# A change to a kernel

A Trainium2 kernel in raw Bass. Each change is traced through the code before it is run; then its result is given, and at the end why.

## The inputs

From the reference program:

~~~python
kernel_name = 'mk_macaron_d1_jaxref_r8_71fec9'
~~~

The reference program's inputs, by name, type and shape:

~~~text
L0_attn_x: float32 [4, 1024, 128]
L0_attn_norm1_scale: float32 [128]
L0_attn_norm2_scale: float32 [128]
L0_attn_Wq: float32 [128, 128]
L0_attn_bq: float32 [128]
L0_attn_Wk: float32 [128, 128]
L0_attn_bk: float32 [128]
L0_attn_Wv: float32 [128, 128]
L0_attn_bv: float32 [128]
L0_attn_Wg: float32 [128, 128]
L0_attn_bg: float32 [128]
L0_attn_Wo: float32 [128, 128]
L0_attn_bo: float32 [128]
L0_attn_router_W: float32 [128, 8]
L0_attn_router_b: float32 [8]
L0_attn_W1: float32 [8, 128, 512]
L0_attn_b1: float32 [8, 512]
L0_attn_W2: float32 [8, 512, 128]
L0_attn_b2: float32 [8, 128]
L0_ffn_router_w: float32 [16, 128]
L0_ffn_gate_up_w: float32 [16, 128, 256]
L0_ffn_down_w: float32 [16, 128, 128]
L0_ffn_shared_gate_w: float32 [256, 128]
L0_ffn_shared_up_w: float32 [256, 128]
L0_ffn_shared_down_w: float32 [128, 256]
~~~

## The kernel

This version passes the check below. Parts that the changes do not touch are left out, as marked.

~~~python
from contextlib import ExitStack
import numpy as np
import concourse.bass as bass
from concourse import mybir
P = 128
D = 128
BATCH = 4
SEQ_TILES = 8
TILES = BATCH * SEQ_TILES
TOKENS = TILES * P
LN_EPS = 1e-5
FFN_EXPERTS = 16
FFN_HID = 128
SHARED = 256
FFN_TILES = 2 * TOKENS // P + FFN_EXPERTS - 1
PAIRS = (FFN_TILES + 1) // 2
MOE_EXPERTS = 8
MOE_HID = 512
HID_CHUNKS = MOE_HID // P
CAPACITY = int(1.25 * (TOKENS / MOE_EXPERTS))
CAP_TILES = CAPACITY // P
MOE_TILES = MOE_EXPERTS * CAP_TILES
MOE_ROWS = MOE_TILES * P
assert CAP_TILES * P == CAPACITY
HEADS = 16
# ... lines 26 to 32 stand in the diff
F32 = mybir.dt.float32
# ... lines 34 to 39 left out
CONST_WIDTHS = dict(
    ident=P, rev=FFN_EXPERTS, minus_half=2 * BATCH, with_eps=2 * BATCH,
# ... lines 42 to 83 left out
    def __init__(self, eng, done):
        self.eng, self.done, self.n = eng, done, 0
# ... lines 86 to 89 left out
class Scope:
    sems = []
    def __init__(self, nc, tag):
        self.nc, self.tag, self.stack = nc, tag, ExitStack()
    def __enter__(self):
        return self
    def __exit__(self, *a):
        self.stack.close()
    def sb(self, name, shape, dt=F32):
        return self.stack.enter_context(self.nc.sbuf_tensor(f"{self.tag}_{name}", shape, dt))
    def ps(self, name, shape=(P, 512), dt=F32):
        return self.stack.enter_context(self.nc.psum_tensor(f"{self.tag}_{name}", list(shape), dt))
    def sem(self, name):
        Scope.sems.append(self.nc.alloc_semaphore(f"{self.tag}_{name}"))
        return Scope.sems[-1]
def free_semaphores(nc):
    nc.clear_and_free_semaphores(Scope.sems)
    Scope.sems = []
# ... lines 108 to 111 left out
def load_first(sp, core, w, x):
    x_steps = x.rearrange("b (j p) d -> j p b d", p=P)
    sp.dma_start(core.x[:, :, 0, :], x_steps[0]).then_inc(core.x_loaded[0], 16)
    sp.dma_start(core.const[:, 0:CONST_FIRST], w["const"][:, 0:CONST_FIRST]).then_inc(core.const_loaded, 16)
    sp.dma_start(core.x[:, :, 1, :], x_steps[1]).then_inc(core.x_loaded[1], 16)
    for dst, src in (
        (core.shared_gate[:], w["shared_gate"]),
        (core.shared_up[:], w["shared_up"]),
        (core.ffn_router[:], w["ffn_router"]),
        (core.shared_down[:], w["shared_down"].rearrange("(h s) c -> s h c", s=P)),
    ):
        sp.dma_start(dst, src).then_inc(core.shared_loaded, 16)
    for j in range(2, SEQ_TILES):
        sp.dma_start(core.x[:, :, j, :], x_steps[j]).then_inc(core.x_loaded[j], 16)
    sp.dma_start(core.const16[:], w["const16"]).then_inc(core.rank_loaded, 16)
    sp.dma_start(core.const[:, CONST_FIRST:], w["const"][:, CONST_FIRST:]).then_inc(core.rank_loaded, 16)
def load_rest(sp, core, w):
# ... lines 129 to 137 left out
    for dst, src in (
# ... lines 139 to 143 left out
        (core.moe_router[:], w["moe_router"]),
# ... lines 145 to 150 stand in the diff
        sp.dma_start(core.w2[:, e, :, :], w["w2"][e].rearrange("(k p) c -> p k c", p=P)).then_inc(core.moe_loaded, 16)
def statistics(nc, link, vec, x, stats, mean_var, ready):
    for b in range(BATCH):
        last = nc.vector.bn_stats(stats[:, b, :], x[:, b, :])
    link(last)
    for b in range(BATCH):
        last = nc.vector.bn_aggr(mean_var[:, b, :], stats[:, b, :])
    last.then_inc(ready, 1)
def top_two(nc, link, values, rev, one_hots, tops, scratch):
    same, first = scratch
    shape = list(values.shape)
    by_row = lambda ap: ap.unsqueeze(len(shape) - 1).to_broadcast(shape)
    rank = rev
    while len(rank.shape) < len(shape):
        rank = rank.unsqueeze(1)
    rank = rank.to_broadcast(shape)
    for k in range(2):
        link(nc.vector.tensor_reduce(tops[k], values, axis=AX, op=ALU.max))
        link(nc.vector.tensor_tensor(same, values, by_row(tops[k]), ALU.is_equal))
        link(nc.vector.tensor_tensor(same, same, rank, ALU.mult))
        link(nc.vector.tensor_reduce(first, same, axis=AX, op=ALU.max))
# ... lines 172 to 175 left out
    def __init__(self, s, rows, back_slot, gates, depth=2):
        self.rows, self.back_slot, self.gates, self.depth = rows, back_slot, gates, depth
        self.got = [s.sb(f"back{k}", [P, 2, BATCH, D]) for k in range(depth)]
        self.arrived = [s.sem(f"back_arrived{k}") for k in range(depth)]
        self.started = 0
        self.used, self.half = s.sem("back_used"), s.sem("back_half")
# ... lines 182 to 201 left out
class PairRows:
    def __init__(self, s, rows, gates, depth):
        self.steps = rows[0:2 * TOKENS, :].rearrange("(k b j p) d -> j p (k b) d", p=P, j=SEQ_TILES, k=2)
        self.gates, self.depth = gates, depth
        self.got = [s.sb(f"pair{k}", [P, 2, BATCH, D]) for k in range(depth)]
        self.arrived = [s.sem(f"pair_arrived{k}") for k in range(depth)]
        self.used, self.half = s.sem("pair_used"), s.sem("pair_half")
    def load(self, sp, j):
        if j >= self.depth:
            sp.wait_ge(self.used, j - self.depth + 1)
        sp.dma_start(self.got[j % self.depth][:].rearrange("p k b d -> p (k b) d"), self.steps[j]
                     ).then_inc(self.arrived[j % self.depth], 16)
    def add(self, nc, vec, x, j):
# ... lines 215 to 222 left out
def shared_down_of(nc, core, hid, down_ps):
    for b in range(BATCH):
        for h in range(2):
# ... lines 226 to 259 stand in the diff
                load(sp)
# ... lines 261 to 338 stand in the diff
                top_two(nc, link, logits[:, :, here, :], core.c("rev"),
# ... lines 340 to 360 stand in the diff
            def turn(j):
                pe.wait_ge(norm_ready, j + 1)
# ... lines 363 to 408 stand in the diff
    with Scope(nc, tag) as s, nc.Block(no_gpsimd_drain=True) as block:
        both = s.sb("both", [P, experts, TILES], F16)
        upto = s.sb("upto", [P, experts, TILES])
# ... lines 412 to 425 left out
        token = core.const16[:, P + P * HOT + (TILES if capacity else 0):][:, 0:TILES]
        repeated = lambda ap, n: ap.unsqueeze(1).to_broadcast([P, n, HOT])
        whose = s.sb("whose", [P, 1])
# ... lines 429 to 439 stand in the diff
        by_expert = lambda ap: ap.rearrange("p t e -> p e t")
        flat = lambda ap: ap.rearrange("p e t -> p (e t)")
        @block.sync
        def _(sp):
            if load:
                load(sp)
        if capacity is None:
# ... lines 447 to 452 stand in the diff
            pool.tensor_tensor(picked[1][:], pick[1], place[:].rearrange("p e t -> p t e"), ALU.mult).then_inc(pool_picked, 1)
# ... lines 454 to 472 stand in the diff
                nc.vector.tensor_scalar(core.gates[:], tanh[:], 0.25, 0.25, ALU.mult, ALU.add)
# ... lines 474 to 486 left out
                nc.vector.tensor_scalar(base[0:tiles, :], ends[0:tiles, :], core.c("part")[0:tiles, :], None,
                                        ALU.is_le, ALU.add, accum_out=whose[0:tiles, :]).then_inc(whose_ready, 1)
# ... lines 489 to 505 left out
            for g in range(groups):
# ... lines 507 to 510 left out
                nc.vector.tensor_tensor(hi_hot[g % 2][:], numbers[:, 0:tiles, :], repeated(hi16[:, here], tiles), ALU.is_equal
                                        ).then_inc(hi_hot_ready, 1)
                nc.vector.tensor_tensor(lo_hot[g % 2][:], numbers, repeated(lo16[:, here], P), ALU.is_equal)
# ... lines 514 to 523 stand in the diff
                nc.vector.tensor_scalar(core.expert_ids[:], whose_ps[0:1, 0:tiles], float(experts - 1), None, ALU.min)
            vec.wait_ge(tokens_done, 1)
            if capacity is None:
                nc.vector.tensor_scalar(core.gather_id[:, 0:tiles], token_ps[:, 0:tiles], float(ID_SHIFT), None, ALU.add)
            else:
# ... lines 529 to 533 left out
                nc.vector.tensor_scalar(second[:], second[:], 0.0, float(TOKENS), ALU.not_equal, ALU.mult)
                link(nc.vector.scalar_tensor_tensor(taken[:], taken[:], 0.0, core.c("empty_row"), ALU.is_equal, ALU.mult))
                link(nc.vector.tensor_tensor(target[:], target[:], second[:], ALU.add))
# ... lines 537 to 559 stand in the diff
                    n = g * HOT + u
                    of_second = capacity is not None and n >= TILES
                    last = nc.tensor.matmul((second_ps if of_second else token_ps)[:, 0:tiles], lo_hot[g % 2][:, :, u], token_hot[g % 2][:, :, u],
# ... lines 563 to 576 stand in the diff
        rows = [s.sb(f"rows{k}", [P, 2, D]) for k in range(ring)]
        rows_t = [s.sb(f"rows_t{k}", [P, 2 * P]) for k in range(2)]
        gate = [s.sb(f"gate{k}", [P, 2, FFN_HID]) for k in range(2)]
# ... lines 580 to 586 stand in the diff
        arrived = [s.sem(f"arrived{k}") for k in range(ring)]
        stored = [s.sem(f"stored{k}") for k in range(2)]
        turned, turn_copied, gu_done, silu_done, hid_ready = (
# ... lines 590 to 595 stand in the diff
            bias_parts = s.sb("bias_parts", [1, 3, BIAS_COLS], BF16)
            split_step, bias_split, bias_stored = s.sem("split_step"), s.sem("bias_split"), s.sem("bias_stored")
# ... lines 598 to 609 left out
        def _(pe):
            expert = {}
            pe.wait_ge(core.experts_loaded, 16 * 2)
            for i in range(PAIRS + 3):
                if i < PAIRS:
                    pe.wait_ge(arrived[i % ring], 32 * (i // ring) + 16 * width(i))
                    for h in range(width(i)):
                        last = nc.tensor.transpose(t_ps[i % 2][:, h * P:(h + 1) * P], rows[i % ring][:, h, :], core.c("ident"))
                    last.then_inc(turned, 1)
                q = i - 1
                if 0 <= q < PAIRS:
                    for h in range(width(q)):
                        expert[2 * q + h] = pe.value_load(
                            core.expert_ids[0:1, 2 * q + h:2 * q + h + 1], min_val=0, max_val=FFN_EXPERTS - 1)
                    pe.wait_ge(turn_copied, q + 1)
# ... lines 625 to 632 left out
                        last = nc.tensor.transpose(ht_ps[q % 2][:, h * P:(h + 1) * P], hid[q % 2][:, h, :], core.c("ident"))
                    last.then_inc(hid_turned, 1)
                q = i - 3
                if 0 <= q < PAIRS:
# ... lines 637 to 639 left out
                    for h in range(width(q)):
# ... lines 641 to 646 stand in the diff
                if i < PAIRS:
                    act.wait_ge(turned, i + 1)
                    if i >= 2:
                        act.wait_ge(gu_done, i - 1)
                    nc.scalar.activation(rows_t[i % 2][:, 0:width(i) * P], t_ps[i % 2][:, 0:width(i) * P], ACT.Copy).then_inc(turn_copied, 1)
                q = i - 1
                if 0 <= q < PAIRS:
                    act.wait_ge(gu_done, q + 1)
                    if q >= 2:
                        act.wait_ge(hid_ready, q - 1)
                    nc.scalar.activation(gate[q % 2][:, 0:width(q), :], gu_ps[q % 2][:, 0:width(q), 0:FFN_HID], ACT.Silu).then_inc(silu_done, 1)
# ... lines 658 to 665 left out
        def _(vec):
# ... lines 667 to 674 left out
            for i in range(PAIRS + 2):
                q = i - 1
                if 0 <= q < PAIRS:
# ... lines 678 to 680 left out
                    nc.vector.tensor_tensor(hid[q % 2][:, 0:width(q), :], gate[q % 2][:, 0:width(q), :],
                                            gu_ps[q % 2][:, 0:width(q), FFN_HID:], ALU.mult).then_inc(hid_ready, 1)
                q = i - 2
                if 0 <= q < PAIRS:
                    vec.wait_ge(hid_turned, q + 1)
# ... lines 686 to 691 stand in the diff
                sp.wait_ge(bias_split, 1)
                for k in range(3):
                    sp.dma_start(core.bias3[k:k + 1, :], bias_parts[:, k, :]).then_inc(bias_stored, 16)
                for k in range(4):
                    sp.dma_start(core.moe_pairs[k * TOKENS // 2:(k + 1) * TOKENS // 2, :].rearrange("(a p) d -> p a d", p=P),
                                 core.zero[:].unsqueeze(1).to_broadcast([P, TILES // 2, D])).then_inc(bias_stored, 16)
# ... lines 698 to 703 left out
class Ring:
    def __init__(self, s, name, plan):
        self.banks = [s.ps(f"{name}{k}") for k in range(2)]
        self.filled = [s.sem(f"{name}_filled{k}") for k in range(2)]
        self.emptied = [s.sem(f"{name}_emptied{k}") for k in range(2)]
        self.at = {use: divmod(n, 2) for n, use in enumerate(plan)}
    def bank(self, *use):
        return self.banks[self.at[use][1]]
    def claim(self, pe, *use):
        turn, k = self.at[use]
# ... lines 714 to 717 left out
    def await_filled(self, eng, *use):
        turn, k = self.at[use]
        eng.wait_ge(self.filled[k], turn + 1)
    def empty(self, ins, *use):
        ins.then_inc(self.emptied[self.at[use][1]], 1)
# ... lines 723 to 729 stand in the diff
    within = lambda j: 0 <= j < S
# ... lines 731 to 735 left out
    with Scope(nc, tag) as s, nc.Block(no_gpsimd_drain=True) as block:
        back = Returned(s, *combine, depth=3)
        stats = s.sb("stats", [P, BATCH, 6])
        mean_var = s.sb("mean_var", [P, BATCH, 2])
        neg_mean, sd = (s.sb(n, [P, BATCH]) for n in ("neg_mean", "sd"))
# ... lines 741 to 743 left out
        offset = [s.sb(f"offset{k}", [P, BATCH]) for k in range(2)]
# ... lines 745 to 765 left out
        same = s.sb("same", [P, BATCH, S, MOE_EXPERTS])
# ... lines 767 to 770 left out
        ring = Ring(s, "ring", plan())
# ... lines 772 to 778 left out
        sig = {n: s.sem(n) for n in names}
        r2_stored = [s.sem(f"r2_stored{k}") for k in range(2)]
        rows = core.moe_rows.rearrange("(b j p) d -> j p b d", p=P, j=S)
        four = lambda ap: ap.rearrange("p (a c) n -> p a c n", c=2)
        kv = kv_ps[:, :, 0:2 * (D + 1)].rearrange("p a (c n) -> p a c n", n=D + 1)
# ... lines 784 to 789 stand in the diff
            for k in range(2):
                sp.wait_ge(r2_stored[k], 16 * (S // 2))
# ... lines 792 to 942 left out
            def measure(j):
                for b in range(BATCH):
                    last = nc.vector.bn_stats(stats[:, b, :], core.x[:, b, j, :])
                link(last)
                for b in range(BATCH):
                    last = nc.vector.bn_aggr(mean_var[:, b, :], stats[:, b, :])
                link(last)
                if j >= 1:
                    vec.wait_ge(sig["rms1_ready"], j)
                nc.vector.tensor_scalar(neg_mean[:], mean_var[:, :, 0], -1.0, None, ALU.mult)
                nc.vector.tensor_tensor(var_pair[j % 2][:], spread(mean_var[:, :, 1], 2, inner=False),
                                        core.c("with_eps").rearrange("p (k b) -> p k b", k=2), ALU.add).then_inc(sig["stats_ready"], 1)
# ... lines 955 to 1029 left out
            def turn(what, j, src):
                ring.claim(pe, what, j)
                for b in range(BATCH):
                    last = nc.tensor.transpose(ring.bank(what, j)[:, b * P:(b + 1) * P], src(b), core.c("ident"))
                ring.fill(last, what, j)
# ... lines 1035 to 1108 left out
                        last = nc.tensor.matmul(ring.bank("logits", i - 3)[:, b * MOE_EXPERTS:(b + 1) * MOE_EXPERTS],
                                                r2_t[:, b * P:(b + 1) * P], core.moe_router[:], start=True, stop=True)
# ... lines 1111 to 1124 left out
    with Scope(nc, tag) as s, nc.Block(no_gpsimd_drain=True) as block:
        rows = [s.sb(f"rows{k}", [P, CAP_TILES, D]) for k in range(2)]
        rows_t = [s.sb(f"rows_t{k}", [P, CAPACITY]) for k in range(2)]
        hid = [s.sb(f"hid{k}", [P, HID_CHUNKS, CAPACITY]) for k in range(2)]
        out = [s.sb(f"out{k}", [P, CAP_TILES, D]) for k in range(2)]
        t_ps = [s.ps(f"t_ps{k}") for k in range(2)]
# ... lines 1131 to 1133 left out
        stored = [s.sem(f"stored{k}") for k in range(2)]
        turned, turn_copied, hid_done, gelu_done, out_done, out_copied = (
            s.sem(n) for n in ("turned", "turn_copied", "hid_done", "gelu_done", "out_done", "out_copied"))
        units = [(c, h) for h in range(2) for c in range(HID_CHUNKS)]
# ... lines 1138 to 1168 left out
            def turn(e):
                for k, (lo, hi) in enumerate(parts):
                    pe.wait_ge(arrived[e % 2][k], 16 * (hi - lo) * (e // 2 + 1))
                    if e >= 1:
                        pe.wait_ge(turn_copied, 2 * (e - 1) + k + 1)
                    for t in range(lo, hi):
                        last = nc.tensor.transpose(t_ps[k][:, (t - lo) * P:(t - lo + 1) * P], rows[e % 2][:, t, :], core.c("ident"))
                    last.then_inc(turned, 1)
# ... lines 1177 to 1213 left out
            def copy_turned(e):
                for k, (lo, hi) in enumerate(parts):
                    vec.wait_ge(turned, 2 * e + k + 1)
                    if e >= 2 and k == 0:
                        vec.wait_ge(hid_done, len(units) * (e - 1))
                    nc.vector.tensor_scalar(rows_t[e % 2][:, lo * P:hi * P], t_ps[k][:, 0:(hi - lo) * P], core.norm2[:], None, ALU.mult
                                            ).then_inc(turn_copied, 1)
# ... lines 1221 to 1233 left out
    with Scope(nc, tag) as s, nc.Block(no_gpsimd_drain=True) as block:
        back = Returned(s, *combine)
        gate = s.sb("gate", [P, 2, BATCH * P])
        hid = [s.sb(f"hid{k}", [P, 2, BATCH * P]) for k in range(2)]
        gate_ps = [s.ps(f"gate_ps{k}") for k in range(2)]
        up_ps = [s.ps(f"up_ps{k}") for k in range(2)]
        down_ps = [s.ps(f"down_ps{k}") for k in range(2)]
        gate_done, up_done, silu_done, hid_ready, down_done, shared_added = (
            s.sem(n) for n in ("gate_done", "up_done", "silu_done", "hid_ready", "down_done", "shared_added"))
# ... lines 1243 to 1256 left out
            def hidden(j):
                for h in range(2):
                    vec.wait_ge(silu_done, 2 * j + h + 1)
                    vec.wait_ge(up_done, 2 * j + h + 1)
                    if h == 0 and j >= 2:
                        vec.wait_ge(down_done, j - 1)
                    nc.vector.tensor_tensor(hid[j % 2][:, h, :], gate[:, h, :], up_ps[h][:], ALU.mult).then_inc(hid_ready, 1)
# ... lines 1264 to 1298 left out
def allocate(nc, stack):
    core = Core()
    def sb(name, shape, dt=F32):
        return stack.enter_context(nc.sbuf_tensor(f"core_{name}", shape, dt))
    core.x = sb("x", [P, BATCH, SEQ_TILES, D])
    core.a1 = sb("a1", [P, BATCH, SEQ_TILES, D])
    core.norm_t = core.a1[:].rearrange("p b j d -> p (b j d)").rearrange("p (j n) -> p j n", j=SEQ_TILES)
    core.const = sb("const", [P, CONST_COLS])
    core.gate_up = sb("gate_up", [P, FFN_EXPERTS, 2 * FFN_HID])
    core.down = sb("down", [P, FFN_EXPERTS, D])
    core.ffn_router = sb("ffn_router", [P, FFN_EXPERTS])
    core.shared_gate = sb("shared_gate", [P, SHARED])
    core.shared_up = sb("shared_up", [P, SHARED])
    core.shared_down = sb("shared_down", [P, 2, D])
    core.qkvg = sb("qkvg", [P, 4, D])
    core.wo = sb("wo", [P, D])
    core.norm1 = sb("norm1", [P, 1])
    core.norm2 = sb("norm2", [P, 1])
# ... lines 1317 to 1324 stand in the diff
    core.zero = sb("zero", [P, D])
# ... lines 1326 to 1332 stand in the diff
    core.moe_gates = sb("moe_gates", [P, 2, TILES])
    core.back_slot = sb("back_slot", [P, 2, TILES], I32)
    core.gather_id = sb("gather_id", [P, 2 * PAIRS], I32)
    core.scatter_id = sb("scatter_id", [P, MOE_TILES], I32)
    core.expert_ids = sb("expert_ids", [1, 2 * PAIRS], I32)
    core.pick = [core.pick_all[:, k, :].rearrange("p (t e) -> p t e", e=FFN_EXPERTS) for k in range(2)]
    core.moe_pick = [core.pick_all[:, k, 0:TILES * MOE_EXPERTS].rearrange("p (t e) -> p t e", e=MOE_EXPERTS) for k in range(2)]
    core.c = lambda name: core.const[:, CONST_AT[name][0]:CONST_AT[name][1]]
    core.norm_rows = nc.dram_tensor("norm_rows", [TOKENS, D], F32, kind="Internal").ap()
    core.ffn_out_rows = nc.dram_tensor("ffn_out_rows", [FFN_TILES * P, D], F32, kind="Internal").ap()
    core.moe_rows = nc.dram_tensor("moe_rows", [TOKENS, D], F32, kind="Internal").ap()
    core.moe_pairs = nc.dram_tensor("moe_pairs", [2 * TOKENS + MOE_ROWS, D], F32, kind="Internal").ap()
    return core
def add_semaphores(nc, core, stack):
    sem = lambda name: stack.enter_context(nc.semaphore(f"core_{name}"))
    core.x_loaded = [sem(f"x_loaded{j}") for j in range(SEQ_TILES)]
    core.const_loaded, core.shared_loaded, core.rank_loaded = sem("const_loaded"), sem("shared_loaded"), sem("rank_loaded")
    core.experts_loaded, core.bias_loaded = sem("experts_loaded"), sem("bias_loaded")
    core.attention_loaded, core.moe_loaded = sem("attention_loaded"), sem("moe_loaded")
    core.out_stored = sem("out_stored")
def build(nc, w, x, out):
    Scope.sems = []
    with ExitStack() as stack:
        core = allocate(nc, stack)
# ... lines 1357 to 1368 stand in the diff
        rank(nc, core, "rank3", core.pick, FFN_EXPERTS, 2 * PAIRS)
        ffn_experts(nc, core, "ffn3")
        ffn_last(nc, core, "last", ffn_back, out)
PLAIN = dict(
    wq="Wq", wk="Wk", wv="Wv", wg="Wg", wo="Wo", bq="bq", bk="bk", bv="bv", bg="bg", bo="bo",
    norm1="norm1_scale", norm2="norm2_scale", moe_router="router_W", router_bias="router_b",
    w1="W1", b1="b1", w2="W2", b2="b2",
# ... lines 1376 to 1401 left out
~~~

## The check

Each version is built for the chip and then run in the instruction-level simulator with its race detector on. The run must end, and the outputs must be finite and agree with the reference within bounds. A version can fail by a data race, a semaphore race, a deadlock, NaN or inf, wrong values, a read of memory that it has not written, or a refusal by the build. The simulator fills memory that was never written with NaN and refuses most reads of bytes that still belong to an earlier tile.

## Change 1, to the kernel above

~~~diff
--- before.py
+++ after.py
@@ -26,7 +26,7 @@
 DK = D // HEADS
 CHUNK = 64
 HOT = 8
-LATE = 2
+FRONT_UNITS, UNITS = 8, 2 * SEQ_TILES
 ATTENTION_AHEAD = (3, 5, 5, 7, 8, 8, 8, 8)
 BIAS_COLS = 5 * D + MOE_EXPERTS * D
 DEN_EPS = 1e-6
@@ -145,6 +145,7 @@
         (core.router_bias[:], w["router_bias"].rearrange("(a e) -> a e", a=1).to_broadcast([P, MOE_EXPERTS])),
     ):
         sp.dma_start(dst, src).then_inc(core.attention_loaded, 16)
+def load_moe(sp, core, w):
     sp.dma_start(core.b1[:], w["b1"]).then_inc(core.moe_loaded, 16)
     for e in range(MOE_EXPERTS):
         sp.dma_start(core.w1[:, e, :], w["w1"][e]).then_inc(core.moe_loaded, 16)
@@ -226,34 +227,49 @@
             last = nc.tensor.matmul(down_ps[:, b * D:(b + 1) * D], hid[:, h, b * P:(b + 1) * P],
                                     core.shared_down[:, h, :], start=(h == 0), stop=(h == 1))
     return last
-def ffn_front(nc, core, tag, combine=None, load=None):
-    shared_steps = 0 if combine else SEQ_TILES - LATE
-    lead = 1 if combine else 2
-    choices_after = {2: (0, 2), 4: (2, 5), 6: (5, 7), 7: (7, 8)} if combine else {1: (0, 2), 3: (2, 4), 7: (4, 8)}
+class SharedUnits:
+    def __init__(self, s, gate, up):
+        self.gate, self.up = gate, up
+        self.gate_ps = [s.ps(f"gate_ps{k}") for k in range(2)]
+        self.up_ps = [s.ps(f"up_ps{k}") for k in range(2)]
+        self.gate_done, self.up_done, self.kept = s.sem("unit_gate_done"), s.sem("unit_up_done"), s.sem("unit_kept")
+    def product(self, nc, pe, core, n, first):
+        j, h = divmod(n, 2)
+        if n - first >= 2:
+            pe.wait_ge(self.kept, n - first - 1)
+        nc.tensor.matmul(self.gate_ps[n % 2][:], core.shared_gate[:, h * P:(h + 1) * P], core.norm_t[:, j, :],
+                         start=True, stop=True).then_inc(self.gate_done, 1)
+        nc.tensor.matmul(self.up_ps[n % 2][:], core.shared_up[:, h * P:(h + 1) * P], core.norm_t[:, j, :],
+                         start=True, stop=True).then_inc(self.up_done, 1)
+    def keep(self, nc, act, n, first):
+        act.wait_ge(self.gate_done, n - first + 1)
+        nc.scalar.activation(self.gate[:, n, :], self.gate_ps[n % 2][:], ACT.Silu)
+        act.wait_ge(self.up_done, n - first + 1)
+        nc.scalar.activation(self.up[:, n, :], self.up_ps[n % 2][:], ACT.Copy).then_inc(self.kept, 1)
+def ffn_front(nc, core, tag, combine=None, load=None, shared=None):
+    S = SEQ_TILES
+    choices_after = {5: ((0, 4),), 7: ((4, 7), (7, 8))} if combine else {7: ((0, 3), (3, 6), (6, 8))}
+    units_after = {4: (0, 1), 5: (1, 2), 6: (2, 3), 7: (3, 4), 8: (4, FRONT_UNITS)} if shared else {}
+    ring = 3
     with Scope(nc, tag) as s, nc.Block(no_gpsimd_drain=True) as block:
-        norm = [s.sb(f"norm{k}", [P, BATCH, D]) for k in range(2)]
-        if shared_steps:
-            gate = s.sb("gate", [P, 2, BATCH * P])
-            hid = [s.sb(f"hid{k}", [P, 2, BATCH * P]) for k in range(2)]
-        stats = s.sb("stats", [P, BATCH, 6])
+        norm = [s.sb(f"norm{k}", [P, BATCH, D]) for k in range(ring)]
+        stats = [s.sb(f"stats{k}", [P, BATCH, 6]) for k in range(2)]
         mean_var = [s.sb(f"mean_var{k}", [P, BATCH, 2]) for k in range(2)]
-        var_eps = s.sb("var_eps", [P, BATCH])
+        var_eps, neg_mean = s.sb("var_eps", [P, BATCH]), s.sb("neg_mean", [P, BATCH])
         rstd = [s.sb(f"rstd{k}", [P, BATCH]) for k in range(2)]
-        logits = s.sb("logits", [P, BATCH, SEQ_TILES, FFN_EXPERTS])
-        same = s.sb("same", [P, BATCH, SEQ_TILES, FFN_EXPERTS])
-        first = s.sb("first", [P, BATCH, SEQ_TILES])
+        offset = [s.sb(f"offset{k}", [P, BATCH]) for k in range(2)]
+        logits = s.sb("logits", [P, BATCH, S, FFN_EXPERTS])
+        same = s.sb("same", [P, BATCH, S, FFN_EXPERTS])
+        first = s.sb("first", [P, BATCH, S])
         t_ps = [s.ps(f"t{k}") for k in range(2)]
-        logits_ps, down_ps = s.ps("logits_ps"), s.ps("down_ps")
-        gate_ps = [s.ps(f"gate_ps{k}") for k in range(2)]
-        up_ps = [s.ps(f"up_ps{k}") for k in range(2)]
-        stats_ready, rstd_ready, pool_step, vec_step = (s.sem(n) for n in ("stats_ready", "rstd_ready", "pool_step", "vec_step"))
+        logits_ps = [s.ps(f"logits_ps{k}") for k in range(2)]
+        units = SharedUnits(s, *shared) if shared else None
+        stats_ready, scale_ready, pool_step, vec_step = (s.sem(n) for n in ("stats_ready", "scale_ready", "pool_step", "vec_step"))
         norm_ready, turned, turn_copied, logits_done, logits_read = (
             s.sem(n) for n in ("norm_ready", "turned", "turn_copied", "logits_done", "logits_read"))
-        gate_done, up_done, silu_done, hid_ready, down_done, x_updated = (
-            s.sem(n) for n in ("gate_done", "up_done", "silu_done", "hid_ready", "down_done", "x_updated"))
-        stored = [s.sem(f"stored{k}") for k in range(2)]
+        stored = [s.sem(f"stored{k}") for k in range(ring)]
         back = PairRows(s, *combine, depth=4) if combine else None
-        rows = core.norm_rows.rearrange("(b j p) d -> j p b d", p=P, j=SEQ_TILES)
+        rows = core.norm_rows.rearrange("(b j p) d -> j p b d", p=P, j=S)
         @block.sync
         def _(sp):
             if load:
@@ -261,78 +277,69 @@
             if back:
                 for j in range(back.depth):
                     back.load(sp, j)
-            for j in range(SEQ_TILES):
-                if back and 1 <= j <= SEQ_TILES - back.depth:
+            for j in range(S):
+                if back and 1 <= j <= S - back.depth:
                     back.load(sp, j + back.depth - 1)
                 sp.wait_ge(norm_ready, j + 1)
-                sp.dma_start(rows[j], norm[j % 2][:]).then_inc(stored[j % 2], 16)
-            for k in range(2):
-                sp.wait_ge(stored[k], 16 * (SEQ_TILES // 2))
+                sp.dma_start(rows[j], norm[j % ring][:]).then_inc(stored[j % ring], 16)
+            for k in range(ring):
+                sp.wait_ge(stored[k], 16 * len(range(k, S, ring)))
         @block.gpsimd
         def _(pool):
             link = Linked(pool, pool_step)
             pool.wait_ge(core.const_loaded, 16)
-            for j in range(SEQ_TILES):
+            for j in range(S):
                 pool.wait_ge(stats_ready, j + 1)
+                pool.tensor_scalar(neg_mean[:], mean_var[j % 2][:, :, 0], -1.0, None, ALU.mult)
                 link(pool.tensor_scalar(var_eps[:], mean_var[j % 2][:, :, 1], LN_EPS, None, ALU.add))
                 if j >= 2:
                     pool.wait_ge(norm_ready, j - 1)
-                pool.tensor_tensor(rstd[j % 2][:], var_eps[:], core.c("minus_half")[:, 0:BATCH], ALU.pow).then_inc(rstd_ready, 1)
+                link(pool.tensor_tensor(rstd[j % 2][:], var_eps[:], core.c("minus_half")[:, 0:BATCH], ALU.pow))
+                pool.tensor_tensor(offset[j % 2][:], neg_mean[:], rstd[j % 2][:], ALU.mult).then_inc(scale_ready, 1)
+                pool.wait_ge(scale_ready, j + 1)
         @block.scalar
         def _(act):
+            def normalise(j):
+                act.wait_ge(scale_ready, j + 1)
+                if j >= ring:
+                    act.wait_ge(turned, j - ring + 1)
+                    act.wait_ge(stored[j % ring], 16 * (j // ring))
+                for b in range(BATCH):
+                    last = nc.scalar.activation(norm[j % ring][:, b, :], core.x[:, b, j, :], ACT.Identity,
+                                                bias=offset[j % 2][:, b:b + 1], scale=rstd[j % 2][:, b:b + 1])
+                last.then_inc(norm_ready, 1)
             def copy_turned(j):
                 act.wait_ge(turned, j + 1)
                 nc.scalar.activation(core.norm_t[:, j, :], t_ps[j % 2][:], ACT.Copy).then_inc(turn_copied, 1)
-            for i in range(-1, SEQ_TILES):
-                if lead == 2 and i + 1 < SEQ_TILES:
-                    copy_turned(i + 1)
-                if i >= 0:
-                    act.wait_ge(logits_done, i + 1)
-                    nc.scalar.activation(logits[:, :, i, :], logits_ps[:, 0:BATCH * FFN_EXPERTS].rearrange("p (b e) -> p b e", b=BATCH),
-                                         ACT.Copy).then_inc(logits_read, 1)
-                    for h in range(2 if i < shared_steps else 0):
-                        act.wait_ge(gate_done, 2 * i + h + 1)
-                        if i >= 1:
-                            act.wait_ge(hid_ready, 2 * (i - 1) + h + 1)
-                        nc.scalar.activation(gate[:, h, :], gate_ps[h][:], ACT.Silu).then_inc(silu_done, 1)
-                if lead == 1 and i + 1 < SEQ_TILES:
-                    copy_turned(i + 1)
-            if shared_steps:
-                for n in range(2 * LATE):
-                    act.wait_ge(gate_done, 2 * shared_steps + n + 1)
-                    nc.scalar.activation(core.late_gate[:, n, :], gate_ps[n % 2][:], ACT.Silu).then_inc(silu_done, 1)
+            def copy_logits(j):
+                act.wait_ge(logits_done, j + 1)
+                nc.scalar.activation(logits[:, :, j, :], logits_ps[j % 2][:, 0:BATCH * FFN_EXPERTS].rearrange("p (b e) -> p b e", b=BATCH),
+                                     ACT.Copy).then_inc(logits_read, 1)
+            for i in range(S + 2):
+                if i < S:
+                    normalise(i)
+                if 0 <= i - 1 < S:
+                    copy_turned(i - 1)
+                if 0 <= i - 2 < S:
+                    copy_logits(i - 2)
+                for n in range(*units_after.get(i - 1, (0, 0))):
+                    units.keep(nc, act, n, 0)
         @block.vector
         def _(vec):
             link = Linked(vec, vec_step)
+            if load:
+                nc.vector.memset(core.zero[:], 0.0)
+                nc.vector.memset(core.ones_bf[:], 1.0)
+                nc.vector.memset(core.ones16[:], 1.0)
             vec.wait_ge(core.const_loaded, 16)
-            def hidden(i, h):
-                vec.wait_ge(silu_done, 2 * i + h + 1)
-                vec.wait_ge(up_done, 2 * i + h + 1)
-                if h == 0 and i >= 2:
-                    vec.wait_ge(down_done, i - 1)
-                nc.vector.tensor_tensor(hid[i % 2][:, h, :], gate[:, h, :], up_ps[h][:], ALU.mult).then_inc(hid_ready, 1)
-            def update_x(q):
-                vec.wait_ge(down_done, q + 1)
-                xq = core.x[:, :, q, :]
-                nc.vector.scalar_tensor_tensor(
-                    xq, down_ps[:].rearrange("p (b d) -> p b d", d=D), 0.5, xq, ALU.mult, ALU.add
-                ).then_inc(x_updated, 1)
             def measure(j):
                 xj = core.x[:, :, j, :]
                 vec.wait_ge(core.x_loaded[j], 16)
                 if back:
                     back.add(nc, vec, xj, j)
-                statistics(nc, link, vec, xj, stats, mean_var[j % 2], stats_ready)
-            def normalise(j):
-                vec.wait_ge(rstd_ready, j + 1)
                 if j >= 2:
-                    vec.wait_ge(turned, j - 1)
-                    vec.wait_ge(stored[j % 2], 16 * (j // 2))
-                for b in range(BATCH):
-                    last = nc.vector.tensor_scalar(
-                        norm[j % 2][:, b, :], core.x[:, b, j, :], mean_var[j % 2][:, b, 0:1],
-                        rstd[j % 2][:, b:b + 1], ALU.subtract, ALU.mult)
-                last.then_inc(norm_ready, 1)
+                    vec.wait_ge(scale_ready, j - 1)
+                statistics(nc, link, vec, xj, stats[j % 2], mean_var[j % 2], stats_ready)
             def choose(begin, end):
                 here = slice(begin, end)
                 vec.wait_ge(logits_read, end)
@@ -340,21 +347,10 @@
                         [core.pick[k].rearrange("p (b j) e -> p b j e", b=BATCH)[:, :, here, :] for k in range(2)],
                         [core.tops[:, k, :].rearrange("p (b j) -> p b j", b=BATCH)[:, :, here] for k in range(2)],
                         (same[:, :, here, :], first[:, :, here]))
-            for i in range(-lead, max(SEQ_TILES, shared_steps + 2)):
-                if i == SEQ_TILES - 1:
-                    choose(*choices_after[i])
-                if 0 <= i - 2 < shared_steps:
-                    update_x(i - 2)
-                if i + lead < SEQ_TILES:
-                    measure(i + lead)
-                if 0 <= i < shared_steps:
-                    hidden(i, 0)
-                if i + lead < SEQ_TILES:
-                    normalise(i + lead)
-                if 0 <= i < shared_steps:
-                    hidden(i, 1)
-                if i in choices_after and i < SEQ_TILES - 1:
-                    choose(*choices_after[i])
+            for j in range(S):
+                measure(j)
+                for part in choices_after.get(j, ()):
+                    choose(*part)
         @block.tensor
         def _(pe):
             pe.wait_ge(core.const_loaded, 16)
@@ -363,46 +359,26 @@
                 if j >= 2:
                     pe.wait_ge(turn_copied, j - 1)
                 for b in range(BATCH):
-                    last = nc.tensor.transpose(t_ps[j % 2][:, b * P:(b + 1) * P], norm[j % 2][:, b, :], core.c("ident"))
+                    last = nc.tensor.transpose(t_ps[j % 2][:, b * P:(b + 1) * P], norm[j % ring][:, b, :], core.c("ident"))
                 last.then_inc(turned, 1)
-            def down(j):
-                pe.wait_ge(hid_ready, 2 * (j + 1))
-                if j >= 1:
-                    pe.wait_ge(x_updated, j)
-                shared_down_of(nc, core, hid[j % 2], down_ps).then_inc(down_done, 1)
-            for i in range(-1, SEQ_TILES):
-                if lead == 2 and i + 1 < SEQ_TILES:
-                    turn(i + 1)
-                if 0 <= i < SEQ_TILES:
-                    pe.wait_ge(turn_copied, i + 1)
-                    pe.wait_ge(core.shared_loaded, 16 * 4)
-                    if i >= 1:
-                        pe.wait_ge(logits_read, i)
-                    for b in range(BATCH):
-                        last = nc.tensor.matmul(
-                            logits_ps[:, b * FFN_EXPERTS:(b + 1) * FFN_EXPERTS], core.norm_t[:, i, b * P:(b + 1) * P],
-                            core.ffn_router[:], start=True, stop=True)
-                    last.then_inc(logits_done, 1)
-                    for h in range(2 if i < shared_steps else 0):
-                        if i >= 1:
-                            pe.wait_ge(silu_done, 2 * (i - 1) + h + 1)
-                        nc.tensor.matmul(gate_ps[h][:], core.shared_gate[:, h * P:(h + 1) * P], core.norm_t[:, i, :],
-                                         start=True, stop=True).then_inc(gate_done, 1)
-                        if i >= 1:
-                            pe.wait_ge(hid_ready, 2 * (i - 1) + h + 1)
-                        nc.tensor.matmul(up_ps[h][:], core.shared_up[:, h * P:(h + 1) * P], core.norm_t[:, i, :],
-                                         start=True, stop=True).then_inc(up_done, 1)
-                if 1 <= i < shared_steps:
-                    down(i - 1)
-                if lead == 1 and i + 1 < SEQ_TILES:
-                    turn(i + 1)
-            if shared_steps:
-                down(shared_steps - 1)
-                for n in range(2 * LATE):
-                    pe.wait_ge(silu_done, 2 * shared_steps + n - 1)
-                    nc.tensor.matmul(gate_ps[n % 2][:], core.shared_gate[:, n % 2 * P:(n % 2 + 1) * P],
-                                     core.norm_t[:, shared_steps + n // 2, :], start=True, stop=True).then_inc(gate_done, 1)
-def rank(nc, core, tag, pick, experts, tiles, capacity=None, load=None, late=()):
+            def route(j):
+                pe.wait_ge(turn_copied, j + 1)
+                pe.wait_ge(core.shared_loaded, 16 * 4)
+                if j >= 2:
+                    pe.wait_ge(logits_read, j - 1)
+                for b in range(BATCH):
+                    last = nc.tensor.matmul(
+                        logits_ps[j % 2][:, b * FFN_EXPERTS:(b + 1) * FFN_EXPERTS], core.norm_t[:, j, b * P:(b + 1) * P],
+                        core.ffn_router[:], start=True, stop=True)
+                last.then_inc(logits_done, 1)
+            for i in range(S + 1):
+                if i < S:
+                    turn(i)
+                if 0 <= i - 1 < S:
+                    route(i - 1)
+                for n in range(*units_after.get(i, (0, 0))):
+                    units.product(nc, pe, core, n, 0)
+def rank(nc, core, tag, pick, experts, tiles, capacity=None, load=None, shared=None):
     cells = experts * TILES
     choices = 2 * TILES
     groups = choices // HOT
@@ -429,11 +405,7 @@
         tanh = s.sb("tanh", [P, 2, TILES])
         behind_ps, total_ps, token_ps, whose_ps = (s.ps(n) for n in ("behind_ps", "total_ps", "token_ps", "whose_ps"))
         second_ps = s.ps("second_ps") if capacity else None
-        if late:
-            halves = [(j, h) for j in late for h in range(2)]
-            hid = s.sb("hid", [P, len(halves), BATCH * P])
-            up_ps, down_ps = [s.ps(f"up_ps{k}") for k in range(2)], s.ps("down_ps")
-            up_done, hid_ready, down_done, x_updated = (s.sem(n) for n in ("up_done", "hid_ready", "down_done", "x_updated"))
+        units = SharedUnits(s, *shared) if shared else None
         both_ready, counted, vec_step, hi_ready, hi_hot_ready, hot_ready, hot_used, tokens_done = (
             s.sem(n) for n in ("both_ready", "counted", "vec_step", "hi_ready", "hi_hot_ready", "hot_ready", "hot_used", "tokens_done"))
         whose_ready, whose_turned, tanh_done = (s.sem(n) for n in ("whose_ready", "whose_turned", "tanh_done"))
@@ -447,6 +419,8 @@
             @block.scalar
             def _(act):
                 nc.scalar.activation(tanh[:], core.tops[:], ACT.Tanh, scale=0.5).then_inc(tanh_done, 1)
+                for n in range(FRONT_UNITS, UNITS if shared else 0):
+                    units.keep(nc, act, n, FRONT_UNITS)
         @block.gpsimd
         def _(pool):
             pool.wait_ge(place_ready, 1)
@@ -454,19 +428,6 @@
         @block.vector
         def _(vec):
             link = Linked(vec, vec_step)
-            def hidden(n):
-                vec.wait_ge(up_done, n + 1)
-                nc.vector.tensor_tensor(hid[:, n, :], core.late_gate[:, n, :], up_ps[n % 2][:], ALU.mult).then_inc(hid_ready, 1)
-            def update_x(k):
-                vec.wait_ge(down_done, k + 1)
-                xj = core.x[:, :, late[k], :]
-                nc.vector.scalar_tensor_tensor(
-                    xj, down_ps[:].rearrange("p (b d) -> p b d", d=D), 0.5, xj, ALU.mult, ALU.add
-                ).then_inc(x_updated, 1)
-            if load:
-                nc.vector.memset(core.zero[:], 0.0)
-                nc.vector.memset(core.ones_bf[:], 1.0)
-                nc.vector.memset(core.ones16[:], 1.0)
             nc.vector.tensor_tensor(both[:], by_expert(pick[0]), by_expert(pick[1]), ALU.add).then_inc(both_ready, 1)
             if capacity is None:
                 vec.wait_ge(tanh_done, 1)
@@ -514,10 +475,6 @@
                 vec.wait_ge(hi_hot_ready, g + 1)
                 nc.vector.tensor_tensor(token_hot[g % 2][:], hi_hot[g % 2][:], repeated(token[:, t:t + HOT], tiles), ALU.mult
                                         ).then_inc(hot_ready, 1)
-                if g < 2 * len(late):
-                    hidden(g)
-                if 0 <= g - 3 and (g - 3) % 2 == 0 and (g - 3) // 2 < len(late):
-                    update_x((g - 3) // 2)
             if capacity is None:
                 nc.vector.tensor_copy(core.back_slot[:], slot[:])
                 vec.wait_ge(whose_turned, 1)
@@ -537,23 +494,19 @@
                 nc.vector.tensor_tensor(core.scatter_id[:, 0:tiles], target[:], taken[:], ALU.add)
         @block.tensor
         def _(pe):
-            def up_of(n):
-                j, h = halves[n]
-                if n >= 2:
-                    pe.wait_ge(hid_ready, n - 1)
-                nc.tensor.matmul(up_ps[n % 2][:], core.shared_up[:, h * P:(h + 1) * P], core.norm_t[:, j, :],
-                                 start=True, stop=True).then_inc(up_done, 1)
+            def shared_units(begin, end):
+                for n in range(begin, end if shared else 0):
+                    units.product(nc, pe, core, n, FRONT_UNITS)
             pe.wait_ge(core.rank_loaded, 16 * 2)
             pe.wait_ge(both_ready, 1)
             nc.tensor.matmul(behind_ps[:, 0:cells], core.const16[:, 0:P], flat(both[:]), start=True, stop=True)
             nc.tensor.matmul(total_ps[:, 0:cells], core.ones16[:], flat(both[:]), start=True, stop=True).then_inc(counted, 1)
+            shared_units(FRONT_UNITS, FRONT_UNITS + 3)
             if capacity is None:
                 pe.wait_ge(whose_ready, 1)
                 nc.tensor.matmul(whose_ps[0:1, 0:tiles], whose[0:tiles, :], core.c("ident")[0:tiles, 0:tiles],
                                  start=True, stop=True).then_inc(whose_turned, 1)
-            if late:
-                up_of(0)
-                up_of(1)
+            shared_units(FRONT_UNITS + 3, FRONT_UNITS + 5)
             for g in range(groups):
                 pe.wait_ge(hot_ready, g + 1)
                 for u in range(HOT):
@@ -563,14 +516,9 @@
                                             start=(n == 0 or (of_second and n == TILES)),
                                             stop=(n == choices - 1 or (capacity is not None and n == TILES - 1)))
                 last.then_inc(tokens_done if g == groups - 1 else hot_used, 1)
-                if g + 2 < 2 * len(late):
-                    up_of(g + 2)
-                if g % 2 == 1 and g < 2 * len(late):
-                    pe.wait_ge(hid_ready, g + 1)
-                    if g >= 3:
-                        pe.wait_ge(x_updated, g // 2)
-                    shared_down_of(nc, core, hid[:, g - 1:g + 1, :], down_ps).then_inc(down_done, 1)
-def ffn_experts(nc, core, tag, prepare=False):
+                if g in (0, 2, 4):
+                    shared_units(FRONT_UNITS + 5 + g // 2, FRONT_UNITS + 6 + g // 2)
+def ffn_experts(nc, core, tag, prepare=False, shared=None):
     ring = 4
     width = lambda pair: min(2, FFN_TILES - 2 * pair)
     with Scope(nc, tag) as s, nc.Block(no_gpsimd_drain=True) as block:
@@ -580,7 +528,9 @@
         hid = [s.sb(f"hid{k}", [P, 2, FFN_HID]) for k in range(2)]
         hid_t = [s.sb(f"hid_t{k}", [P, 2 * P]) for k in range(2)]
         out = [s.sb(f"out{k}", [P, 2, D]) for k in range(2)]
-        t_ps = [s.ps(f"t_ps{k}") for k in range(2)]
+        t_both = s.ps("t_ps")
+        t_ps = [t_both[:, k * 2 * P:(k + 1) * 2 * P] for k in range(2)]
+        down_ps = s.ps("down_ps")
         gu_ps = [s.ps(f"gu_ps{k}", [P, 2, 2 * FFN_HID]) for k in range(2)]
         ht_ps = [s.ps(f"ht_ps{k}") for k in range(2)]
         out_ps = [s.ps(f"out_ps{k}") for k in range(2)]
@@ -590,6 +540,7 @@
             s.sem(n) for n in ("turned", "turn_copied", "gu_done", "silu_done", "hid_ready"))
         hid_turned, hid_copied, out_done, out_copied = (
             s.sem(n) for n in ("hid_turned", "hid_copied", "out_done", "out_copied"))
+        shared_ready, shared_done, x_updated = s.sem("shared_ready"), s.sem("shared_done"), s.sem("x_updated")
         stores = core.ffn_out_rows.rearrange("(a p) d -> p a d", p=P)
         if prepare:
             rest = s.sb("rest", [1, BIAS_COLS])
@@ -641,6 +592,12 @@
                         last = nc.tensor.matmul(out_ps[q % 2][:, h * P:(h + 1) * P], hid_t[q % 2][:, h * P:(h + 1) * P],
                                                 core.down[:, expert.pop(2 * q + h), :], start=True, stop=True)
                     last.then_inc(out_done, 1)
+                if shared and i % 4 == 3 and i // 4 < SEQ_TILES:
+                    j = i // 4
+                    pe.wait_ge(shared_ready, j + 1)
+                    if j >= 1:
+                        pe.wait_ge(x_updated, j)
+                    shared_down_of(nc, core, shared[0][:, 2 * j:2 * j + 2, :], down_ps).then_inc(shared_done, 1)
         @block.scalar
         def _(act):
             for i in range(PAIRS + 3):
@@ -686,6 +643,15 @@
                     if q >= 2:
                         vec.wait_ge(out_done, q - 1)
                     nc.vector.tensor_copy(hid_t[q % 2][:, 0:width(q) * P], ht_ps[q % 2][:, 0:width(q) * P]).then_inc(hid_copied, 1)
+                if shared and i % 4 == 1 and i // 4 < SEQ_TILES:
+                    both = [part[:, i // 4 * 2:i // 4 * 2 + 2, :] for part in shared]
+                    nc.vector.tensor_tensor(both[0], both[0], both[1], ALU.mult).then_inc(shared_ready, 1)
+                if shared and i % 4 == 0 and 1 <= i // 4 <= SEQ_TILES:
+                    j = i // 4 - 1
+                    vec.wait_ge(shared_done, j + 1)
+                    xj = core.x[:, :, j, :]
+                    nc.vector.scalar_tensor_tensor(xj, down_ps[:].rearrange("p (b d) -> p b d", d=D), 0.5, xj, ALU.mult, ALU.add
+                                                   ).then_inc(x_updated, 1)
         @block.sync
         def _(sp):
             if prepare:
@@ -723,7 +689,7 @@
     def await_emptied(self, eng, *use):
         turn, k = self.at[use]
         eng.wait_ge(self.emptied[k], turn + 1)
-def attention(nc, core, tag, combine):
+def attention(nc, core, tag, combine, load):
     S = SEQ_TILES
     first, end = -4, S + 6
     zcols = D + HEADS
@@ -784,6 +750,7 @@
         num = num_ps[:, :, 0:2 * zcols].rearrange("p a (c n) -> p a c n", n=zcols)
         @block.sync
         def _(sp):
+            load(sp)
             for j in range(S):
                 sp.wait_ge(sig["r2_ready"], j + 1)
                 sp.dma_start(rows[j], r2[j % 2][:]).then_inc(r2_stored[j % 2], 16)
@@ -1317,8 +1284,10 @@
     core.moe_router = sb("moe_router", [P, MOE_EXPERTS])
     core.router_bias = sb("router_bias", [P, MOE_EXPERTS])
     core.b1 = sb("b1", [P, MOE_EXPERTS * HID_CHUNKS])
-    core.w1 = sb("w1", [P, MOE_EXPERTS, MOE_HID])
-    core.w2 = sb("w2", [P, MOE_EXPERTS, HID_CHUNKS, D])
+    core.moe_w = sb("moe_w", [P, 2, MOE_EXPERTS * MOE_HID])
+    core.w1 = core.moe_w[:, 0, :].rearrange("p (e n) -> p e n", e=MOE_EXPERTS)
+    core.w2 = core.moe_w[:, 1, :].rearrange("p (e k c) -> p e k c", e=MOE_EXPERTS, k=HID_CHUNKS)
+    core.shared_ups = core.moe_w[:].rearrange("p k n -> p (k n)").rearrange("p (u n) -> p u n", u=UNITS)
     core.bias_row = sb("bias_row", [1, BIAS_COLS])
     core.bias3 = sb("bias3", [3, BIAS_COLS], BF16)
     core.const16 = sb("const16", [P, P + P * HOT + 2 * TILES], F16)
@@ -1326,7 +1295,6 @@
     core.ones16 = sb("ones16", [P, P], F16)
     core.ones_bf = sb("ones_bf", [3, P], BF16)
     core.pick_all = stack.enter_context(nc.sbuf_tensor("core_pick", [P, 2, TILES * FFN_EXPERTS], F32))
-    core.late_gate = sb("late_gate", [P, 2 * LATE, BATCH * P])
     core.tops = sb("tops", [P, 2, TILES])
     core.logits = sb("logits", [P, TILES, MOE_EXPERTS])
     core.gates = sb("gates", [P, 2, TILES])
@@ -1357,12 +1325,13 @@
         add_semaphores(nc, core, stack)
         ffn_back = (core.ffn_out_rows, core.back_slot, core.gates)
         moe_back = (core.moe_pairs, core.moe_gates)
-        ffn_front(nc, core, "front1", load=lambda sp: load_first(sp, core, w, x))
-        rank(nc, core, "rank1", core.pick, FFN_EXPERTS, 2 * PAIRS, load=lambda sp: load_rest(sp, core, w),
-             late=range(SEQ_TILES - LATE, SEQ_TILES))
-        ffn_experts(nc, core, "ffn1", prepare=True)
+        with Scope(nc, "phase1") as first:
+            shared = (first.sb("shared_gates", [P, UNITS, BATCH * P]), core.shared_ups)
+            ffn_front(nc, core, "front1", load=lambda sp: load_first(sp, core, w, x), shared=shared)
+            rank(nc, core, "rank1", core.pick, FFN_EXPERTS, 2 * PAIRS, load=lambda sp: load_rest(sp, core, w), shared=shared)
+            ffn_experts(nc, core, "ffn1", prepare=True, shared=shared)
         free_semaphores(nc)
-        attention(nc, core, "attn", ffn_back)
+        attention(nc, core, "attn", ffn_back, load=lambda sp: load_moe(sp, core, w))
         rank(nc, core, "rank2", core.moe_pick, MOE_EXPERTS, MOE_TILES, CAPACITY)
         moe_experts(nc, core, "moe")
         ffn_front(nc, core, "front3", moe_back)
~~~

### Trace

1. The hunks, in order.
- `LATE` goes; `FRONT_UNITS, UNITS = 8, 16`.
- `load_moe` is split off `load_rest` (b1, w1, w2 on `moe_loaded`).
- New `SharedUnits`: four banks and three semaphores.
- `ffn_front`: norm ring of 3; `stats` and `logits_ps` doubled; `offset` new, with two copies; normalising moves from Vector to Scalar; `scale_ready` replaces `rstd_ready`; memsets move here.
- `rank`: units 8..15 replace the late work.
- `ffn_experts`: `t_ps` becomes two halves of one bank `t_both`; `down_ps`, `shared_ready`, `shared_done` and `x_updated` are new.
- `attention` calls `load(sp)`.
- `allocate`: `moe_w` holds w1 and w2, aliased as `shared_ups`; `late_gate` goes.
- `build`: scope `phase1` holds `shared_gates`.

2. Does any block need more than 8 banks? Front1 takes t 2 + logits 2 + units 4 = 8. Rank1 takes 4 + 4 = 8, since `second_ps` needs a capacity. Experts take t 1 + down 1 + gu 2 + ht 2 + out 2 = 8; `gu_ps` is 2*256*4 = 2048 bytes, one bank. All fit exactly.

3. SBUF: `shared_gates` adds 16*512*4 = 32 KiB and `late_gate` releases 8 KiB. The large core tensors are x 16, a1 16, gate_up 16, down 8, moe_w 32, bias rows about 10 and pick 4 KiB, near 115 KiB with the small ones. With 32 KiB of gates and roughly 30 KiB of expert buffers this stays well under 208 KiB.

4. Alias size: `moe_w` is 2*8*512 = 8192 floats, and `shared_ups` is 16*512 = 8192. Could w1 or w2 land on live ups? Their loads are now issued only by `load(sp)` in `attention`, after the ffn1 block whose Vector work reads the ups. The printed `load_rest` no longer issues them. Waits on `moe_loaded` are in lines left out.

5. Pool in the front. `neg_mean`, then linked `var_eps`, then linked `rstd`, then `offset` with `.then_inc(scale_ready, 1)`, then `pool.wait_ge(scale_ready, j + 1)`. The next `neg_mean` write therefore follows the old read. `offset` reads `neg_mean` after two linked later instructions; each core handles its own partitions in turn, and a wait on completion covers all cores. At j=2, `norm_ready >= 1` means normalise(0) is done, so `rstd[0]` and `offset[0]` are free.

6. Vector in the front. measure(2) waits `scale_ready >= 1`, after Pool's reads of `mean_var[0]` for j=0. That also implies bn_aggr(0) is done, so `stats[0]` is free. Measure(7) waits for 6, covering j=5, the last user of slot 1.

7. Scalar normalise. At j=3 it waits `turned >= 1` and `stored[0] >= 16`; at j=7, slot 1, `turned >= 5` and `stored[1] >= 32` (stores 1 and 4). Final store counts are 3, 3 and 2, and `len(range(k, S, ring))` gives those. The value x*rstd + (-mean*rstd) equals the removed formula. Both scale and bias are `[P,1]` operands, which the Trainium skill, in "ScalarE: Activation LUTs", permits. The `core.x` write reaches this read through `stats_ready` and `scale_ready`.

8. Can the front deadlock? PE i=4 runs turn 4, route 3, unit 0; Scalar i=5 keeps unit 0. PE i=8 runs units 4..7: unit 5 needs `kept >= 4`, and unit 3 is kept at Scalar i=8 without needing unit 4. Unit 6 needs keep 4 at Scalar i=9, preceded only by copy_logits(7), already fed. Unit 7 reads `norm_t[3]`, long copied. Front3's `choose(0, 4)` at j=5 needs logits 3, copied at Scalar i=5 after normalise(5), and measure(5) precedes the choice. At j=7 all measurements are issued before the choices. No cycle.

9. The logits banks: route(2) waits `logits_read >= 1`, so bank 0 has been emptied. Unit n waits `kept >= n-first-1`, which means unit n-2 is out of both its banks. The waits protect whole banks here.

10. Rank1: units 8, 9, 10 after `counted`, then 11, 12, then 13, 14, 15 at g = 0, 2, 4. Eight products meet eight keeps. Scalar needs only tanh first. `ones16`, `zero` and `ones_bf` were written in the previous block, ahead of the PE read.

11. Experts, the shared part: FFN_TILES = 79, PAIRS = 40. Vector multiplies at i=1,5,...,29; PE goes down at i=3,...,31; Vector updates at i=4,...,32 of 42 trips. PE i=7 waits `x_updated >= 1`, raised at Vector i=4; Vector i=4 waits `shared_done >= 1`, raised at PE i=3. This advances, and `down_ps` is never written while being read. Each h=0/h=1 pair finishes before the next column group starts, so the cleared bits do no harm.

12. Experts, the transposes. `t_ps = [t_both[:, k * 2 * P:(k + 1) * 2 * P] for k in range(2)]` makes slot 0 bytes 0..1023 and slot 1 bytes 1024..2047 of one bank, in all four quadrants. Does a wait hold transposes i+1 until copy i is finished?
- PE i=0: waits `arrived[0]`, writes slot 0, raises `turned` to 1. No q is in range.
- PE i=1: waits only `arrived[1] >= 32`, then writes slot 1. The wait `turn_copied >= 1` comes after these transposes.
- Scalar i=0: waits `turned >= 1`, then reads slot 0.
Once both gathers have landed, the read of slot 0 and the write of slot 1 are unordered.

13. A middle trip, i=10 to 11. Scalar copy 10 waits `turned >= 11` and `gu_done >= 9`. After transposes 10, PE waits `turn_copied >= 10` (copy 9) and, for q=8, for the product of pair 8, whose Silu Scalar ran in trip 9, before copy 10. Pair 7's output needs older work still. Transposes 11 then follow with no printed wait naming copy 10. The new shared step is tied to Vector, not to that copy. Middle PE waits stand partly in omitted lines, but the i=0/i=1 case has none between, as every q is negative at i=0. The last pair, i=39, shows the same pattern against copy 38.

14. Are disjoint bytes enough? The Trainium skill, in "PSUM — Partial Sum Buffer", says that TensorE writing and ScalarE reading one bank and quadrant together collide, even at disjoint columns, and that guarding must be by bank. Before the change each slot was its own bank, and one copy's lag was harmless. Now two-deep buffering lies inside a single bank. In steady trips the gate/up matmuls probably outlast copy i, so actual overlap is likeliest at the start; the missing order holds on every schedule.

15. Weighing. Of the remaining risks, the front ring and the down chain are closed by quoted waits, the unit counts by matching numbers, and the aliasing by the loads coming after the ffn1 block. One fault is left: PE transposes i+1 against Scalar's copy i in `t_both`, first met in ffn1 at pairs 0 and 1. The forecast is a PSUM bank conflict. The doubt is whether the detector judges by bank and by order, or only by bytes or by real overlap in time; in the latter cases the version would probably pass.

Verdict before the run: it fails with a data race (chance of passing: 42 in 100).

### Result

The version failed with a data race.

~~~text
PsumBankConflict: PSUM bank conflict (core 0): PE WRITE(ffn1_t_ps) and the earlier Activation READ(ffn1_t_ps) both use PSUM bank 0, partitions 0-31, and nothing orders them: the earlier instruction is Activation instruction #82 and engine PE is only synchronized with Activation instructions through #81.
Prior Instruction I-3377 : ACT Activation wait:S[ffn1_turned]>=1 out=[dt.float32@ffn1_rows_t0_set:[[256, 128], [1, 256]]] in=[dt.float32@ffn1_t_ps_set:[[512, 128], [1, 256]], 0, 1, 0] func=ActivationFunctionType.Copy  update:S[ffn1_turn_copied]++1
Current Instruction I-1126 :  PE Matmult wait:S[ffn1_arrived1]>=32 out=[dt.float32@ffn1_t_ps_set+256:[[512, 128], [1, 128]]] in=[dt.float32@core_const_set:[[1009, 128], [1, 128]], dt.float32@ffn1_rows1_set:[[256, 128], [1, 128]]] start_tensor_calc=True stop_tensor_calc=True is_transpose=True tile_size=(128, 128) tile_position=(0, 0) 
~~~

## Trying a fix

Step 12 found it. Activation #82 is copy 0 reading `ffn1_t_ps`; PE is synchronized only through #81. I-1126, waiting just for `ffn1_arrived1`, writes at +256, slot 1 of bank 0. Transposes i must wait for copy i-1; all eight banks are taken, so splitting `t_both` cannot serve.

~~~diff
--- before.py
+++ after.py
@@ -565,4 +565,6 @@
                 if i < PAIRS:
                     pe.wait_ge(arrived[i % ring], 32 * (i // ring) + 16 * width(i))
+                    if i >= 1:
+                        pe.wait_ge(turn_copied, i)
                     for h in range(width(i)):
                         last = nc.tensor.transpose(t_ps[i % 2][:, h * P:(h + 1) * P], rows[i % ring][:, h, :], core.c("ident"))
~~~

Copy i-1 now finishes before transposes i write, and copy i already waits for `turned`, so accesses to the bank alternate in both ffn1 and ffn3. The wait asks for nothing newer than copy i-1, whose printed needs, `turned >= i` and `gu_done >= i-2`, come from earlier PE trips, so a cycle is unlikely. The count i is reached by copies 0 to i-1. The remaining risk is a later fault, such as `moe_w` loading in attention with its waits left out. Chance of passing: 87 in 100.

The patched version passed the check.

The pass bears out that ordering transposes i after copy i-1 is enough; the patched version was not run on a chip. It cures the fault and keeps the change whole. It gives up the overlap of transposes i with copy i-1. The later wait `turn_copied >= q + 1` repeats the same count in trips 1 to 39 but is still needed at i=40. The check reported no further fault.

## Why change 1 failed

The deciding rule is in the Trainium skill's "PSUM — Partial Sum Buffer": a TensorE write and a ScalarE read of one bank and quadrant at once collide even at disjoint columns, and the read can return wrong data. Before the change each slot had its own bank, whose next writer, two trips later, followed the wait for its copy. A chip can be harmed whenever the two overlap; how often was not measured.

The trace in hindsight. The forecast was right, and steps 12 to 14 decided it. The failing run settles step 15's doubt: the checker judges by bank, since the columns are disjoint (0..255 and 256..383), and by missing order, since its message says that nothing orders them. That run says nothing of the lines that follow. Step 13's middle trip rested partly on left-out PE waits, as it said; step 5 rested on `Linked`, whose body is left out. The patched version leaves the front, rank and down-chain lines alone and passes with them, which supports those steps without testing each alone.

To carry over. When two double-buffer slots in PSUM are merged into one bank to free space, check that every access to one slot is ordered, before or after, against each access that another engine makes to the other slot in the same quadrants, reads against reads included. Separate banks had supplied that protection without any wait.
